# A change to a kernel

A Trainium2 kernel in Tile for eight cores. Each change is traced through the code before it is run; then its result is given, and at the end why.

## The inputs

From the reference program:

~~~python
kernel_name = 'mk_seq_postln_d1_jaxref_r8_1cb8d7'
~~~

The reference program's inputs, by name, type and shape, before any split over the cores:

~~~text
L0_attn_hidden_states: bfloat16 [4, 256, 256]
L0_attn_ln_w: bfloat16 [256]
L0_attn_ln_b: bfloat16 [256]
L0_attn_W_in: bfloat16 [256, 1288]
L0_attn_dt_bias: bfloat16 [8]
L0_attn_A_log: bfloat16 [8]
L0_attn_D: bfloat16 [8]
L0_attn_norm_w: bfloat16 [512]
L0_attn_W_out: bfloat16 [512, 256]
L0_attn_fc1_w: bfloat16 [256, 1024]
L0_attn_fc1_b: bfloat16 [1024]
L0_attn_fc2_w: bfloat16 [1024, 256]
L0_attn_fc2_b: bfloat16 [256]
L0_ffn_w_fc: bfloat16 [640, 256]
L0_ffn_w_proj: bfloat16 [256, 640]
~~~

## The kernel

This version passes the check below.

~~~python
import contextlib
import concourse.bass as bass
import concourse.tile as tile
from concourse import mybir
AF = mybir.ActivationFunctionType
OP = mybir.AluOpType
BF = mybir.dt.bfloat16
F32 = mybir.dt.float32
PSUM = bass.MemoryType.PSUM
EPS = 1e-5
def input_shard_spec():
    every = ("core_a", "core_b", "hbm")
    return {
        "L0_attn_hidden_states": (("core_a", "core_b"), None, None),
        "L0_ffn_w_fc": (every, None),
        "L0_ffn_w_proj": (every, None),
    }
def kernel(tc, ins, outs):
    nc = tc.nc
    x_in = ins["L0_attn_hidden_states"].ap()
    out = outs[0]
    V, S, G, T, Y = nc.vector, nc.scalar, nc.gpsimd, nc.tensor, nc.sync
    with contextlib.ExitStack() as st:
        sb = st.enter_context(tc.sbuf_pool(name="sb", bufs=1))
        ps = st.enter_context(tc.tile_pool(name="ps", bufs=1, space=PSUM))
        st.enter_context(tc.manual_schedule())
        def sbt(shape, dt, name):
            return sb.tile(shape, dt, name=name)
        def bank(n, name, dt=F32):
            return ps.tile([128, 512 if dt == F32 else 1024], dt, name=name, tag=f"b{n}")
        def mm(o, l, r, start=False, stop=False):
            T.matmul(o, l, r, start=start, stop=stop, skip_group_check=True)
        x2 = sbt([128, 2, 256], BF, "x2")
        W = sbt([128, 2, 776], BF, "W")
        Wz = sbt([128, 2, 512], BF, "Wz")
        F1 = sbt([128, 2, 1024], BF, "F1")
        Wo = sbt([128, 4, 256], BF, "Wo")
        F2 = sbt([128, 8, 256], BF, "F2")
        wfs = sbt([80, 256], BF, "wfs")
        wps = sbt([32, 640], BF, "wps")
        rows = sbt([128, 16], BF, "rows")
        lw = sbt([128, 128], BF, "lw")
        rowb = sbt([128, 8], BF, "rowb")
        lwb = sbt([128, 128], BF, "lwb")
        rowd = sbt([128, 256], BF, "rowd")
        w_in = ins["L0_attn_W_in"].ap().rearrange("(c p) n -> p c n", p=128)
        asum = sbt([128, 2], F32, "asum")
        asums = sbt([128, 8, 2, 2], F32, "asums")
        qf = sbt([128, 2, 8, 80], BF, "qf")
        qp = sbt([128, 8, 160], BF, "qp")
        every = sbt([128, 8, 256], BF, "every")
        V.memset(lw[:], 0.0)
        V.memset(lwb[:], 0.0)
        V.memset(rows[:], 0.0)
        V.memset(rowb[:], 0.0)
        V.memset(rowd[:], 0.0)
        Y.dma_start(out=x2[:], in_=x_in[0].rearrange("(h p) f -> p h f", p=128))
        S.dma_start(out=lw[0:2, :], in_=ins["L0_attn_ln_w"].ap().rearrange("(k p) -> k p", p=128))
        S.dma_start(out=lw[2:4, :], in_=ins["L0_attn_ln_b"].ap().rearrange("(k p) -> k p", p=128))
        S.preload_act_table_set("natural_log_exp_and_others")
        S.dma_start(out=lwb[0:4, :], in_=ins["L0_attn_norm_w"].ap().rearrange("(c p) -> c p", p=128))
        S.dma_start(out=lwb[4:12, :], in_=ins["L0_attn_fc1_b"].ap().rearrange("(k p) -> k p", p=128))
        Y.dma_start(out=wfs[:], in_=ins["L0_ffn_w_fc"].ap())
        Y.dma_start(out=W[:], in_=w_in[:, :, 512:1288])
        Y.dma_start(out=wps[:], in_=ins["L0_ffn_w_proj"].ap())
        Y.dma_start(out=Wz[:], in_=w_in[:, :, 0:512])
        Y.dma_start(out=F1[:], in_=ins["L0_attn_fc1_w"].ap().rearrange("(c p) n -> p c n", p=128))
        Y.dma_start(out=Wo[:], in_=ins["L0_attn_W_out"].ap().rearrange("(c p) n -> p c n", p=128))
        Y.dma_start(out=F2[:], in_=ins["L0_attn_fc2_w"].ap().rearrange("(c p) n -> p c n", p=128))
        onesb = sbt([128, 128], BF, "onesb")
        G.memset(onesb[:], 1.0)
        ident = sbt([128, 128], BF, "ident")
        G.affine_select(ident[:], onesb[:], pattern=[[-1, 128]], compare_op=OP.is_equal, fill=0.0,
                        base=0, channel_multiplier=1)
        G.dma_start(out=rows[0:1, 0:8], in_=ins["L0_attn_A_log"].ap().unsqueeze(0))
        G.dma_start(out=rows[0:1, 8:16], in_=ins["L0_attn_dt_bias"].ap().unsqueeze(0))
        tri = sbt([128, 128], BF, "tri")
        G.affine_select(tri[:], onesb[:], pattern=[[1, 128]], compare_op=OP.is_ge, fill=0.0,
                        base=0, channel_multiplier=-1)
        G.dma_start(out=rowb[0:1, 0:8], in_=ins["L0_attn_D"].ap().unsqueeze(0))
        G.dma_start(out=rowd[0:1, :], in_=ins["L0_attn_fc2_b"].ap().unsqueeze(0))
        half_g = G.partition_id() % 2
        cc = st.enter_context(tc.collective(replica_groups=[list(range(8))], sems=7,
                                            shared_outs=[asums[:], qf[:], qp[:], every[:]]))
        xown = sbt([128, 256], BF, "xown")
        G.tensor_copy(xown[:], x2[:, bass.ds(half_g, 1), :].rearrange("p a f -> p (a f)"))
        epst = sbt([128, 1], F32, "epst")
        V.memset(epst[:], EPS)
        tab = sbt([128, 2], F32, "tab")
        V.memset(tab[:, 0:1], 0.0)
        V.memset(tab[:, 1:2], 1.0)
        eps2 = sbt([128, 1], F32, "eps2")
        V.memset(eps2[:], 2048 * EPS)
        mhalf = sbt([128, 1], F32, "mhalf")
        V.memset(mhalf[:], -0.5)
        half_v = V.partition_id() % 2
        ident2 = sbt([128, 128], BF, "ident2")
        V.tensor_scalar(ident2[:], ident[:], 2.0, None, op0=OP.mult)
        maskn = sbt([128, 128], BF, "maskn")
        V.tensor_scalar(maskn[:], tri[:], 1.0, 30000.0, op0=OP.subtract, op1=OP.mult)
        stri = sbt([128, 128], BF, "stri")
        V.tensor_tensor(stri[:], onesb[:], tri[:], op=OP.subtract)
        sel0 = ident[:, 0:1].to_broadcast([128, 128])
        mask4 = maskn[:].unsqueeze(1).to_broadcast([128, 4, 128])
        sm = bank(0, "sm")
        seg = [bank(1 + g, f"seg{g}") for g in range(2)]
        pt = [bank(3, "ptp", BF), bank(4, "pto", BF)]
        wt = bank(5, "wt", BF)
        wb = bank(7, "wb")
        pm = bank(6, "pm")
        pA = pm[:, 256:264]
        def warm(n, b):
            for _ in range(n):
                mm(b[:], ident[:], onesb[:].unsqueeze(1).to_broadcast([128, 4, 128]), start=True, stop=True)
        warm(5, wb)
        mm(pA, sel0, rows[:, 0:8], start=True, stop=True)
        mm(seg[0][:], ident[:], mask4, start=True)
        mm(sm[:, 112:116], lw[:], ident[:, 0:4], start=True, stop=True)
        mm(seg[1][:], ident[:], mask4, start=True)
        st6 = [sbt([128, 6], F32, f"st6{t}") for t in range(2)]
        mv1 = [sbt([128, 2], F32, f"mv1{t}") for t in range(2)]
        rs1 = [sbt([128, 1], F32, f"rs1{t}") for t in range(2)]
        xn = [sbt([128, 256], BF, f"xn{t}") for t in range(2)]
        for t in range(2):
            V.bn_stats(st6[t][:], x2[:, t, :])
            V.bn_aggr(mv1[t][:], st6[t][:])
            S.activation(rs1[t][:], mv1[t][:, 1:2], AF.Ln, bias=epst[:])
            S.activation(rs1[t][:], rs1[t][:], AF.Exp, scale=-0.5)
        Apos = sbt([128, 8], F32, "Apos")
        S.activation(Apos[:], pA, AF.Exp)
        S.preload_act_table_set("softplus")
        wT = sbt([128, 320], BF, "wT")
        V.tensor_scalar(xn[0][:], x2[:, 0, :], mv1[0][:, 0:1], rs1[0][:], op0=OP.subtract, op1=OP.mult)
        lnf = sbt([128, 4], F32, "lnf")
        V.tensor_copy(lnf[:], sm[:, 112:116])
        halfm = sbt([128, 1], F32, "halfm")
        V.tensor_copy(halfm[:], tab[:, bass.ds(half_v, 1)])
        V.tensor_scalar(xn[1][:], x2[:, 1, :], mv1[1][:, 0:1], rs1[1][:], op0=OP.subtract, op1=OP.mult)
        for c in range(2):
            T.transpose(pt[0][:, c * 128:(c + 1) * 128], xn[0][:, c * 128:(c + 1) * 128], ident[:])
        for t in range(2):
            for c in range(2):
                T.transpose(pt[1][:, (t * 2 + c) * 128:(t * 2 + c + 1) * 128], xn[t][:, c * 128:(c + 1) * 128], ident[:])
        for c in range(2):
            T.transpose(wt[:, c * 80:(c + 1) * 80], wfs[:, c * 128:(c + 1) * 128], ident[0:80, 0:80])
        for c in range(5):
            T.transpose(wt[:, 160 + c * 32:192 + c * 32], wps[:, c * 128:(c + 1) * 128], ident[0:32, 0:32])
        mm(pm[:, 0:256], ident2[:], xown[:], start=True)
        pd = pm[:, 272:288]
        mm(sm[:, 48:56], sel0, rowb[:], start=True, stop=True)
        mm(pm[:, 0:256], sel0, rowd[:])
        mm(sm[:, 56:66], lwb[:], ident[:, 0:10], start=True, stop=True)
        cols = sbt([128, 18], F32, "cols")
        Db, nb = cols[:, 0:8], cols[:, 8:18]
        hso = sbt([128, 2, 128], BF, "hso")
        hsp = [sbt([128, 128], BF, f"hsp{c}") for c in range(2)]
        for c in range(2):
            V.tensor_scalar(hsp[c][:], pt[0][:, c * 128:(c + 1) * 128], lnf[:, c:c + 1], lnf[:, 2 + c:3 + c],
                            op0=OP.mult, op1=OP.add)
        S.activation(cols[:], sm[:, 48:66], AF.Copy)
        for c in range(2):
            V.tensor_scalar(hso[:, c, :], pt[1][:, bass.ds(half_v * 256 + c * 128, 128)], lnf[:, c:c + 1], lnf[:, 2 + c:3 + c],
                            op0=OP.mult, op1=OP.add)
        Wc = [sbt([128, 4, 2, 64], BF, f"Wc{c}") for c in range(2)]
        for c, eng in ((0, G), (1, G)):
            eng.tensor_copy(Wc[c][:].rearrange("p k g n -> p g k n"),
                            W[:, c, 256:768].rearrange("p (g k n) -> p g k n", g=2, k=4))
        V.tensor_copy(wT[:], wt[:, 0:320])
        V.tensor_reduce(asum[:], wt[:, 0:320].rearrange("p (w n) -> p w n", w=2), mybir.AxisListType.X, OP.add, apply_absolute_value=True)
        asp = sbt([128, 2, 2], BF, "asp")
        G.tensor_copy(asp[:, 0, :], asum[:])
        G.tensor_tensor(asp[:, 1, :], asum[:], asp[:, 0, :], op=OP.subtract)
        pxb = bank(4, "pxb")
        pxp = bank(3, "pxp")
        mm(pd[:, 0:16], sel0, rows[:, 8:16].unsqueeze(1).to_broadcast([128, 2, 8]))
        mm(pd[:, 0:8], hso[:, 0, :], W[:, 0, 768:776])
        mm(pd[:, 8:16], hsp[0][:], W[:, 0, 768:776])
        mm(pd[:, 8:16], hsp[1][:], W[:, 1, 768:776])
        mm(pd[:, 0:8], hso[:, 1, :], W[:, 1, 768:776], stop=True)
        for c in range(2):
            mm(pxb[:, 0:128], hso[:, c, :], W[:, c, 0:128], start=(c == 0))
        for c in range(2):
            mm(pxb[:, 128:256], W[:, c, 128:256], hso[:, c, :], stop=(c == 1))
        pc = bank(7, "pc")
        for k in range(4):
            for c in range(2):
                mm(pc[:, k * 128:(k + 1) * 128], Wc[c][:, k].rearrange("p g n -> p (g n)"), hso[:, c, :],
                   start=(k == 0 and c == 0), stop=(k == 3 and c == 1))
        for c in range(2):
            mm(pxp[:, 0:256], hsp[c][:], W[:, c, 0:256], start=(c == 0), stop=(c == 1))
        dt = sbt([128, 16], F32, "dt")
        S.activation(dt[:], pd[:, 0:16], AF.Softplus)
        S.preload_act_table_set("exp_and_others")
        dtA = sbt([128, 2, 8], BF, "dtA")
        V.scalar_tensor_tensor(dtA[:], dt[:].rearrange("p (t h) -> p t h", t=2), -1.0,
                               Apos[:].unsqueeze(1).to_broadcast([128, 2, 8]), op0=OP.mult, op1=OP.mult)
        dtAn = sbt([128, 8], BF, "dtAn")
        V.tensor_tensor(dtAn[:], dt[:, 0:8], Apos[:], op=OP.mult)
        mm(sm[:, 72:80], stri[:], dtA[:, 1, :], start=True, stop=True)
        xbs = sbt([128, 512], BF, "xbs")
        V.tensor_copy(xbs[:, 256:512], pxb[:, 0:256])
        ew = sbt([128, 8], F32, "ew")
        xo = xbs[:, 256:384].rearrange("p (g q) -> p g q", g=2)
        xp = xbs[:, 0:128].rearrange("p (g q) -> p g q", g=2)
        CT = sbt([128, 4, 128], BF, "CT")
        for e in range(2):
            V.tensor_copy(CT[:, 2 * e:2 * e + 2, :], pc[:, e * 256:(e + 1) * 256].rearrange("p (k i) -> p k i", k=2))
        V.tensor_copy(xbs[:, 0:256], pxp[:, 0:256])
        S.activation(ew[:], sm[:, 72:80], AF.Exp)
        wp = sbt([128, 8], F32, "wp")
        V.scalar_tensor_tensor(wp[:], dt[:, 8:16], halfm[:], ew[:], op0=OP.mult, op1=OP.mult)
        for g in range(2):
            for k in range(4):
                h = g * 4 + k
                mm(seg[g][:, k * 128:(k + 1) * 128], dtA[:, 0, h:h + 1].to_broadcast([128, 128]), tri[:])
            mm(seg[g][:], tri[:], dtAn[:, g * 4:g * 4 + 4].unsqueeze(2).to_broadcast([128, 4, 128]), stop=True)
        def headmul(eng, dst, src, sc):
            eng.tensor_tensor(dst, src.unsqueeze(2).to_broadcast([128, 2, 4, 64]),
                              sc.rearrange("p (g k) -> p g k", g=2).unsqueeze(3).to_broadcast([128, 2, 4, 64]),
                              op=OP.mult)
        th = [sbt([128, 256], BF, f"th{g}") for g in range(2)]
        xdt = sbt([128, 2, 4, 64], BF, "xdt")
        headmul(G, xdt[:], xo, dt[:, 0:8])
        xw = sbt([128, 2, 4, 64], BF, "xw")
        headmul(G, xw[:], xp, wp[:])
        pg = [bank(4, "pg0"), bank(5, "pg1")]
        L = [sbt([128, 512], BF, f"L{g}") for g in range(2)]
        M = [sbt([128, 512], BF, f"M{g}") for g in range(2)]
        for g in range(2):
            mm(pg[g][:, 0:256], xbs[g * 64:(g + 1) * 64, 384:512], CT[g * 64:(g + 1) * 64, 0:2, :], start=True)
        for g in range(2):
            mm(pg[g][:, 256:512], xbs[g * 64:(g + 1) * 64, 384:512], CT[g * 64:(g + 1) * 64, 2:4, :], stop=True)
            S.activation(L[g][:], seg[g][:], AF.Exp)
        pE = bank(7, "pE")
        for k in range(4):
            for g in range(2):
                h = g * 4 + k
                mm(pE[g * 64:(g + 1) * 64, k * 128:(k + 1) * 128], dtA[:, 0, h:h + 1].to_broadcast([128, 64]), tri[:],
                   start=(k == 0), stop=(k == 3))
        mm(pm[:, 288:292], onesb[:], asp[:].rearrange("p a w -> p (a w)"))
        E = sbt([128, 4, 128], BF, "E")
        S.activation(E[:], pE[:].rearrange("p (k i) -> p k i", k=4), AF.Exp)
        V.tensor_tensor(M[0][:], pg[0][:], L[0][:], op=OP.mult)
        asl = sbt([128, 2, 2], F32, "asl")
        V.tensor_copy(asl[:], pm[:, 288:292].rearrange("p (a w) -> p a w", a=2))
        V.tensor_tensor(M[1][:], pg[1][:], L[1][:], op=OP.mult)
        inc = cc.remote_dma_broadcast_einops(asums[:], asl[:], remote_sem=cc.sems[0], repeat="R p a f -> S p R a f")
        cc.wait_inc(cc.sems[0], inc, acquire=[asums[:]])
        Dx = sbt([128, 2, 4, 64], BF, "Dx")
        headmul(G, Dx[:], xo, Db)
        Ce = sbt([128, 4, 128], BF, "Ce")
        V.tensor_tensor(Ce[:], CT[:], E[:], op=OP.mult)
        pz = [bank(3, "pz0")[:, 0:256], sm[:, 256:512]]
        h1 = sbt([128, 8, 128], BF, "h1")
        ph = [bank(1, "ph0"), bank(2, "ph1")]
        def fc1(n):
            b, k = n // 4, n % 4
            for c in range(2):
                mm(ph[b][:, k * 128:(k + 1) * 128], F1[:, c, n * 128:(n + 1) * 128], hso[:, c, :],
                   start=(n == 0 and c == 0), stop=(k == 3 and c == 1))
        for m in range(4):
            for c in range(2):
                mm(pz[m // 2][:, (m % 2) * 128:(m % 2 + 1) * 128], Wz[:, c, m * 128:(m + 1) * 128], hso[:, c, :],
                   start=(m % 2 == 0 and c == 0), stop=(m % 2 == 1 and c == 1))
        for g in range(2):
            S.activation(th[g][:], pz[g], AF.Tanh, scale=0.5)
        S.preload_act_table_set("gelu_apprx_tanh_and_others")
        for n in range(4):
            fc1(n)
        mm(ph[1][:, 256:512], lwb[:], ident[:, 10:12].unsqueeze(2).to_broadcast([128, 2, 128]), start=True)
        pS = bank(7, "pS")
        for g in range(2):
            mm(pS[g * 64:(g + 1) * 64, 0:256], xbs[:, 128 + g * 64:192 + g * 64], xw[:, g].rearrange("p k q -> p (k q)"),
               start=True, stop=True)
        py = [bank(4, "py0"), bank(5, "py1")]
        def yt(g, k):
            return py[g][(k % 2) * 64:(k % 2 + 1) * 64, (k // 2) * 128:(k // 2 + 1) * 128]
        for g in range(2):
            for k in range(4):
                mm(yt(g, k), xdt[:, g, k, :], M[g][:, k * 128:(k + 1) * 128], start=(k < 2))
        zs = sbt([128, 512], BF, "zs")
        gss = [slice(g * 256, (g + 1) * 256) for g in range(2)]
        def gate(g):
            V.scalar_tensor_tensor(zs[:, gss[g]], th[g][:], 1.0, pz[g], op0=OP.add, op1=OP.mult)
        gate(0)
        Sp = sbt([128, 4, 64], BF, "Sp")
        V.tensor_copy(Sp[:], pS[:, 0:256].rearrange("p (k q) -> p k q", k=4))
        asr = sbt([128, 2], F32, "asr")
        V.tensor_reduce(asr[:], asums[:].rearrange("p r a w -> p w r a"), mybir.AxisListType.XY, OP.add)
        N = 640 * 256
        thr = sbt([128, 2], F32, "thr")
        am = sbt([128, 2], F32, "am")
        ffs = sbt([128, 1], F32, "ffs")
        lt = [sbt([128, 160], BF, f"lt{w}") for w in range(2)]
        ql = [sbt([128, 160], BF, f"ql{w}") for w in range(2)]
        def below(w, eng):
            eng.tensor_scalar(lt[w][:], wT[:, w * 160:(w + 1) * 160], -1.0, thr[:, w:w + 1], op0=OP.mult, op1=OP.is_gt)
        def ternary(w):
            V.scalar_tensor_tensor(ql[w][:], wT[:, w * 160:(w + 1) * 160], thr[:, w:w + 1], lt[w][:], op0=OP.is_gt,
                                   op1=OP.subtract)
        for n in range(4):
            S.activation(h1[:, n, :], ph[0][:, n * 128:(n + 1) * 128], AF.Gelu_apprx_tanh, bias=nb[:, 4 + n:5 + n])
        gate(1)
        V.tensor_scalar(thr[:], asr[:], 0.7 / N, 0.7e-5, op0=OP.mult, op1=OP.max)
        fc1(4)
        for g in range(2):
            for m in range(2):
                mm(py[g][:, m * 128:(m + 1) * 128], Dx[:, g, 2 * m:2 * m + 2, :].rearrange("p k q -> p (k q)"), ident[:])
        for g in range(2):
            gs = slice(g * 64, (g + 1) * 64)
            for k in range(4):
                mm(yt(g, k), Sp[gs, k, :], Ce[gs, k, :], stop=(k >= 2))
        fc1(5)
        fc1(6)
        fc1(7)
        yg = [sbt([128, 2, 128], BF, f"yg{g}") for g in range(2)]
        y2 = [sbt([128, 2, 128], BF, f"y2{g}") for g in range(2)]
        sq = sbt([128, 256], BF, "sq")
        sst = sbt([128, 1], F32, "sst")
        def gated(g):
            V.tensor_tensor(yg[g][:], py[g][:, 0:256].rearrange("p (m i) -> p m i", m=2),
                            zs[:, g * 256:(g + 1) * 256].rearrange("p (m i) -> p m i", m=2), op=OP.mult)
        gated(0)
        below(0, V)
        gated(1)
        ternary(0)
        V.tensor_tensor(y2[1][:], yg[1][:], yg[1][:], op=OP.mult)
        for n in (4, 5):
            S.activation(h1[:, n, :], ph[1][:, (n - 4) * 128:(n - 3) * 128], AF.Gelu_apprx_tanh, bias=nb[:, 4 + n:5 + n])
        S.activation(h1[:, 6:8, :], ph[1][:, 256:512].rearrange("p (k i) -> p k i", k=2), AF.Gelu_apprx_tanh)
        def norm_w(c):
            G.tensor_scalar(Wo[:, c, :], Wo[:, c, :], nb[:, c:c + 1], 512.0 ** 0.5, op0=OP.mult, op1=OP.mult)
        for c in range(3):
            norm_w(c)
        G.tensor_tensor(y2[0][:], yg[0][:], yg[0][:], op=OP.mult)
        norm_w(3)
        pa = bank(3, "pa")
        def out_proj(c):
            mm(pa[:, 0:256], yg[c // 2][:, c % 2, :], Wo[:, c, :], start=(c == 0), stop=(c == 3))
        def fc2(n):
            mm(pm[:, 0:256], h1[:, n, :], F2[:, n, :], stop=(n == 7))
        fc2(0)
        fc2(1)
        out_proj(0)
        fc2(2)
        out_proj(1)
        fc2(3)
        fc2(4)
        pw = bank(7, "pw")
        for c in range(2):
            mm(pw[:, 0:80], onesb[:], ql[0][:, c * 80:(c + 1) * 80], start=(c == 0), stop=(c == 1))
        qc = sbt([128, 2, 80], BF, "qc")
        V.scalar_tensor_tensor(qc[:], pw[:, 0:80].unsqueeze(1).to_broadcast([128, 2, 80]), -1.0 / 256,
                               ql[0][:].rearrange("p (c n) -> p c n", c=2), op0=OP.mult, op1=OP.add)
        pq = bank(4, "pq")
        for c in range(4):
            mm(pq[:, 0:1], y2[c // 2][:, c % 2, :], onesb[:, 0:1], start=(c == 0), stop=(c == 3))
        S.activation(sst[:], pq[:, 0:1], AF.Identity, bias=eps2[:])
        out_proj(2)
        out_proj(3)
        fc2(5)
        fc2(6)
        fc2(7)
        below(1, V)
        ternary(1)
        inc = cc.remote_dma_broadcast_einops(qf[:], qc[:], remote_sem=cc.sems[1], repeat="R p c f -> S p c R f")
        cc.wait_inc(cc.sems[1], inc, acquire=[qf[:]])
        rms = sbt([128, 1], F32, "rms")
        G.tensor_tensor(rms[:], sst[:], mhalf[:], op=OP.pow)
        inc = cc.remote_dma_broadcast_einops(qp[:], ql[1][:], remote_sem=cc.sems[2], repeat="R p f -> S p R f")
        cc.wait_inc(cc.sems[2], inc, acquire=[qp[:]])
        G.tensor_scalar(am[:], asr[:], 1.0 / N, 1e-5, op0=OP.mult, op1=OP.max)
        G.tensor_scalar(ffs[:], am[:, 0:1], am[:, 0:1], 1.0, op0=OP.mult, op1=OP.mult)
        G.tensor_tensor(ffs[:], ffs[:], am[:, 1:2], op=OP.mult)
        pasb = sbt([128, 256], F32, "pasb")
        S.activation(pasb[:], pa[:, 0:256], AF.Copy)
        wb2 = bank(0, "wb2")
        warm(2, wb2)
        vb = sbt([128, 256], BF, "vb")
        v = sbt([128, 256], F32, "v")
        vs = sbt([128, 1], F32, "vs")
        V.scalar_tensor_tensor(vb[:], pasb[:], rms[:], pm[:, 0:256], op0=OP.mult, op1=OP.add, accum_out=vs[:])
        vm = sbt([128, 1], F32, "vm")
        G.tensor_scalar(vm[:], vs[:], -1.0 / 256, None, op0=OP.mult)
        px = [bank(1, "px0", BF), bank(4, "px1", BF)]
        vbT = [sbt([128, 128], BF, f"vbT{c}") for c in range(2)]
        for c in range(2):
            T.transpose(px[c][:, 0:128], vb[:, c * 128:(c + 1) * 128], ident[:])
            V.tensor_copy(vbT[c][:], px[c][:, 0:128])
        V.scalar_tensor_tensor(v[:], pasb[:], rms[:], pm[:, 0:256], op0=OP.mult, op1=OP.add)
        ss2 = sbt([128, 1], F32, "ss2")
        rs2 = sbt([128, 1], F32, "rs2")
        S.activation(sq[:, 0:256], vb[:], AF.Square, scale=-256.0, bias=vs[:], accum_out=ss2[:])
        x1 = sbt([128, 256], F32, "x1")
        fsc = sbt([128, 1], F32, "fsc")
        G.tensor_scalar(ss2[:], ss2[:], 2.0 ** -24, EPS, op0=OP.mult, op1=OP.add)
        G.tensor_tensor(rs2[:], ss2[:], mhalf[:], op=OP.pow)
        G.tensor_scalar(fsc[:], rs2[:], rs2[:], ffs[:], op0=OP.mult, op1=OP.mult)
        G.tensor_scalar(x1[:], v[:], vm[:], rs2[:], op0=OP.add, op1=OP.mult)
        parts = [(0, 2), (2, 4), (4, 5)]
        h2 = [sbt([128, b - a, 128], BF, f"h2{a}") for a, b in parts]
        r2 = [sbt([128, b - a, 128], BF, f"r2{a}") for a, b in parts]
        pf = [bank(2, "pf0"), bank(5, "pf1"), bank(0, "pf2")]
        for i, (a, b) in enumerate(parts):
            for c in range(2):
                for n in range(a, b):
                    mm(pf[i][:, (n - a) * 128:(n - a + 1) * 128], qf[:, c].rearrange("p r f -> p (r f)")[:, n * 128:(n + 1) * 128],
                       vbT[c][:], start=(n == a and c == 0), stop=(n == b - 1 and c == 1))
        def pfv(i):
            a, b = parts[i]
            return pf[i][:, 0:(b - a) * 128].rearrange("p (a b) -> p a b", a=b - a)
        S.activation(r2[1][:], pfv(1), AF.Relu)
        S.activation(h2[1][:], r2[1][:], AF.Square)
        S.preload_act_table_set("natural_log_exp_and_others")
        V.tensor_scalar(r2[0][:], pfv(0), 0.0, None, op0=OP.max)
        V.tensor_tensor(h2[0][:], r2[0][:], r2[0][:], op=OP.mult)
        V.tensor_scalar(r2[2][:], pfv(2), 0.0, None, op0=OP.max)
        V.tensor_tensor(h2[2][:], r2[2][:], r2[2][:], op=OP.mult)
        pz2 = bank(7, "pz2")
        for i in (0, 1, 2):
            a, b = parts[i]
            for n in range(a, b):
                mm(pz2[:, 0:256], h2[i][:, n - a, :], qp[:, :, n * 32:(n + 1) * 32], start=(n == 0), stop=(n == 4))
        v2 = sbt([128, 256], F32, "v2")
        V.scalar_tensor_tensor(v2[:], pz2[:, 0:256], fsc[:], x1[:], op0=OP.mult, op1=OP.add)
        st3 = sbt([128, 6], F32, "st3")
        V.bn_stats(st3[:], v2[:])
        mv3 = sbt([128, 2], F32, "mv3")
        V.bn_aggr(mv3[:], st3[:])
        rs3 = sbt([128, 1], F32, "rs3")
        S.activation(rs3[:], mv3[:, 1:2], AF.Ln, bias=epst[:])
        S.activation(rs3[:], rs3[:], AF.Exp, scale=-0.5)
        mine = sbt([128, 256], BF, "mine")
        vc = sbt([128, 256], BF, "vc")
        V.tensor_scalar(vc[:], v2[:], mv3[:, 0:1], None, op0=OP.subtract)
        V.tensor_scalar(mine[:], vc[:], rs3[:], None, op0=OP.mult)
        outp = out.rearrange("b (h p) f -> p (b h) f", p=128)
        cuts = [0, 30, 62, 95, 128]
        pieces = [slice(a, b) for a, b in zip(cuts, cuts[1:])]
        incs = [cc.remote_dma_broadcast_einops(every[rs], mine[rs, :], remote_sem=cc.sems[3 + p], repeat="R p f -> S p R f")
                for p, rs in enumerate(pieces)]
        for p, rs in enumerate(pieces):
            cc.wait_inc(cc.sems[3 + p], incs[p], acquire=[every[rs]])
            (S, Y)[p % 2].dma_start(out=outp[rs, 1:8, :], in_=every[rs, 1:8, :])
            if p == 0:
                G.dma_start(out=outp[:, 0, :], in_=mine[:])
~~~

## The check

Each version is built for the chip and then run in the instruction-level simulator with its race detector on. The run must end, and the outputs must be finite and agree with the reference within bounds. A version can fail by a data race, a semaphore race, a deadlock, NaN or inf, wrong values, a read of memory that it has not written, or a refusal by the build. The simulator fills memory that was never written with NaN and refuses most reads of bytes that still belong to an earlier tile. Tile gives a tile its slot at its first write; tiles of one tag take their slots in the order in which the code first writes them, while other ready work may be reordered; a deadlock over slots is found when the kernel is built.

## Change 1, to the kernel above

~~~diff
--- before.py
+++ after.py
@@ -80,7 +80,7 @@
         G.dma_start(out=rowb[0:1, 0:8], in_=ins["L0_attn_D"].ap().unsqueeze(0))
         G.dma_start(out=rowd[0:1, :], in_=ins["L0_attn_fc2_b"].ap().unsqueeze(0))
         half_g = G.partition_id() % 2
-        cc = st.enter_context(tc.collective(replica_groups=[list(range(8))], sems=7,
+        cc = st.enter_context(tc.collective(replica_groups=[list(range(8))], sems=8,
                                             shared_outs=[asums[:], qf[:], qp[:], every[:]]))
         xown = sbt([128, 256], BF, "xown")
         G.tensor_copy(xown[:], x2[:, bass.ds(half_g, 1), :].rearrange("p a f -> p (a f)"))
@@ -363,8 +363,9 @@
         fc2(7)
         below(1, V)
         ternary(1)
-        inc = cc.remote_dma_broadcast_einops(qf[:], qc[:], remote_sem=cc.sems[1], repeat="R p c f -> S p c R f")
-        cc.wait_inc(cc.sems[1], inc, acquire=[qf[:]])
+        for c, sem in enumerate((1, 7)):
+            inc = cc.remote_dma_broadcast_einops(qf[:, c], qc[:, c, :], remote_sem=cc.sems[sem], repeat="R p f -> S p R f")
+            cc.wait_inc(cc.sems[sem], inc, acquire=[qf[:, c]])
         rms = sbt([128, 1], F32, "rms")
         G.tensor_tensor(rms[:], sst[:], mhalf[:], op=OP.pow)
         inc = cc.remote_dma_broadcast_einops(qp[:], ql[1][:], remote_sem=cc.sems[2], repeat="R p f -> S p R f")
@@ -379,7 +380,10 @@
         vb = sbt([128, 256], BF, "vb")
         v = sbt([128, 256], F32, "v")
         vs = sbt([128, 1], F32, "vs")
-        V.scalar_tensor_tensor(vb[:], pasb[:], rms[:], pm[:, 0:256], op0=OP.mult, op1=OP.add, accum_out=vs[:])
+        vsh = [sbt([128, 1], F32, f"vs{c}") for c in range(2)]
+        for c in range(2):
+            cs = slice(c * 128, (c + 1) * 128)
+            V.scalar_tensor_tensor(vb[:, cs], pasb[:, cs], rms[:], pm[:, cs], op0=OP.mult, op1=OP.add, accum_out=vsh[c][:])
         vm = sbt([128, 1], F32, "vm")
         G.tensor_scalar(vm[:], vs[:], -1.0 / 256, None, op0=OP.mult)
         px = [bank(1, "px0", BF), bank(4, "px1", BF)]
@@ -387,6 +391,8 @@
         for c in range(2):
             T.transpose(px[c][:, 0:128], vb[:, c * 128:(c + 1) * 128], ident[:])
             V.tensor_copy(vbT[c][:], px[c][:, 0:128])
+            if c == 0:
+                V.tensor_tensor(vs[:], vsh[0][:], vsh[1][:], op=OP.add)
         V.scalar_tensor_tensor(v[:], pasb[:], rms[:], pm[:, 0:256], op0=OP.mult, op1=OP.add)
         ss2 = sbt([128, 1], F32, "ss2")
         rs2 = sbt([128, 1], F32, "rs2")
@@ -401,8 +407,8 @@
         h2 = [sbt([128, b - a, 128], BF, f"h2{a}") for a, b in parts]
         r2 = [sbt([128, b - a, 128], BF, f"r2{a}") for a, b in parts]
         pf = [bank(2, "pf0"), bank(5, "pf1"), bank(0, "pf2")]
-        for i, (a, b) in enumerate(parts):
-            for c in range(2):
+        for c in range(2):
+            for i, (a, b) in enumerate(parts):
                 for n in range(a, b):
                     mm(pf[i][:, (n - a) * 128:(n - a + 1) * 128], qf[:, c].rearrange("p r f -> p (r f)")[:, n * 128:(n + 1) * 128],
                        vbT[c][:], start=(n == a and c == 0), stop=(n == b - 1 and c == 1))
~~~

### Trace

1. Hunks in order.
 (a) `sems=7` becomes `sems=8`: one more collective semaphore.
 (b) The single broadcast of `qc` into `qf` on `cc.sems[1]` becomes two, `qf[:, c]` from `qc[:, c, :]`, on `cc.sems[1]` and `cc.sems[7]`.
 (c) The one `scalar_tensor_tensor` that wrote `vb` and `vs` (through `accum_out`) becomes two, over columns 0:128 and 128:256, whose accumulators are the new tiles `vs0` and `vs1` (`vsh`).
 (d) A `V.tensor_tensor` that writes `vs` from `vsh[0]` and `vsh[1]` is put inside the transpose loop, at c == 0.
 (e) The `pf` matmul loop has `c` outside and `i` inside; banks 2, 5 and 0.

2. Hunk (a) and the indices. Uses are `cc.sems[0]` (asums), 1 and 7 (qf halves), 2 (qp), and `cc.sems[3 + p]` for p = 0..3, which gives 3, 4, 5, 6. All of 0..7 are used, one transfer each, and 8 are declared. Could two in-flight transfers share a semaphore? The tuple `(1, 7)` meets none of 3..6, so no increments mix.

3. Hunk (b), shapes. `qf` is [128, 2, 8, 80], so `qf[:, c]` is [128, 8, 80]. `qc[:, c, :]` is [128, 80]. The pattern "R p f -> S p R f" matches [p, R, f] with R = 8, the same form that `qp[:]` [128, 8, 160] takes from `ql[1][:]` [128, 160]. Trip c = 0 writes elements 0..639 of each partition's row, trip c = 1 writes 640..1279; these are disjoint. Each has its own wait, with `acquire=[qf[:, c]]`, and the two together cover the whole tile. The readers are `qf[:, c].rearrange("p r f -> p (r f)")`, each inside one acquired half. The Python name `inc` is rebound per trip and consumed by the wait directly after, so no stale value is used. `qf[:]` remains in `shared_outs`. The source `qc` is written in full by one Vector instruction before the loop. This hunk holds on the printed lines.

4. Hunk (c), operands. For c = 0, `cs` = 0:128; for c = 1, 128:256. Each instruction reads `pasb[:, cs]` from SBUF, `rms[:]` as a pointer scalar and `pm[:, cs]` from PSUM. The Trainium skill's PSUM page permits a Vector instruction one tensor input from PSUM, and only `pm` is in PSUM here. The output `vb[:, cs]` is bf16 in SBUF, and `vsh[c][:]` is fp32 [128, 1], a legal accumulator as `vs[:]` was. `pm` columns 0:256 are complete after `fc2(7)` with stop, and the reads stay within them. So `vb` is wholly written, and `vs0`, `vs1` hold the half sums. The tile `vs`, however, is no longer written by this statement: `accum_out=vs[:]` is gone.

5. Who writes `vs`, and before which read? Following the code down from hunk (c):
 - `vs = sbt([128, 1], F32, "vs")` only names the tile.
 - the two `scalar_tensor_tensor` instructions write `vb`, `vs0`, `vs1`.
 - `G.tensor_scalar(vm[:], vs[:], -1.0 / 256, None, op0=OP.mult)` reads `vs`.
 - then `px` and `vbT` are named; trip c = 0 transposes and copies `vbT[0]`.
 - only then `V.tensor_tensor(vs[:], vsh[0][:], vsh[1][:], op=OP.add)` writes `vs`.
 Thus the Pool read precedes the sole write in code order. No `memset` of `vs` appears anywhere, and nothing else names it as an output.

6. Could the tracking put the add ahead of the Pool read? Dependencies are taken from the order in which the code makes accesses. At the Pool instruction there is no earlier writer of `vs`, so there is no read-after-write edge and no wait on the add. When the add is met afterwards, the recorded relation is write-after-read: the Vector add must stay behind the Pool read. The order that is enforced is therefore the wrong one, and `tc.manual_schedule()` at the top gives no ground for moving the add above it. The tile also has no earlier write that would give it its slot by the time of the read. Whether the builder or the simulator speaks first about that is not in the printed lines; either way, the access is a read of bytes never written under that name.

7. What follows if the read were let through? The bytes of `vs` are NaN-filled, so `vm` would be NaN, `G.tensor_scalar(x1[:], v[:], vm[:], rs2[:], ...)` would make `x1` NaN, and `v2` and the output after it. That NaN is a consequence of the read in step 5. There is no data race here: the pair on `vs` is ordered, only in the wrong direction.

8. Other reader of `vs`: `S.activation(sq[:, 0:256], vb[:], AF.Square, scale=-256.0, bias=vs[:], accum_out=ss2[:])` stands after the loop, behind the add, so it would take the true sum. Its values agree with the former ones up to fp32 rounding. The add itself has two SBUF inputs, both starting at partition 0, so the quadrant hazard does not apply.

9. Hunk (d), neighbours. The add sits on Vector between the copies of `vbT[0]` and `vbT[1]`. Both of its inputs were written by the earlier Vector instructions, and Tile supplies the waits. The transposes read `vb` halves that are written. Banks 1 and 4 go to `px0` and `px1` as before.

10. Hunk (e), accumulation. For c = 0: i = 0 writes bank 2, n = 0 with start and n = 1 without; i = 1 writes bank 5, n = 2 start and n = 3; i = 2 writes bank 0, n = 4 start. For c = 1 all five add, with stop at n = 1, 3, 4. Does a start clear another open group's bits? The PSUM page limits the clearing to the bank that is written, and each of the three banks gets one start. Inside bank 2, n = 1 at c = 0 finds cleared bits and overwrites columns 128:256; at c = 1 it adds. Sums are the same. Tags b2, b5 and b0 each gain no new tile, so slot order within a tag is not altered.

11. Weighing. Semaphores, broadcast shapes, the accumulator split and the matmul reorder hold. The fault is the Pool read of `vs` for `vm`, ahead of the only write of that tile, certain on every schedule since the tracked order keeps the write behind it. NaN in the output would come only later, through `vm` and `x1`. The forecast is a failure as a read of memory never written, with a smaller chance that it is reported as NaN or by the builder.

Verdict before the run: it reads memory that it has not written, or goes out of bounds (chance of passing: 3 in 100).

### Result

The version read memory that it had not written, or went out of bounds.

~~~text
concourse.bass_interp.WorkerFailure: Worker process crashed during simulation: 1 (exit code 1), 2 (exit code 1), 3 (exit code 1), 4 (exit code 1), 5 (exit code 1), 6 (exit code 1), 7 (exit code 1), 8 (exit code 1)
Worker 1 raised RuntimeError: Attempt to read data for sbuf tensor vs_479 (id: 95) accessed memory that's uninitialized
(The other workers' errors are in this exception's `raised`, and on stderr.)
~~~

## Trying a fix

Step 5 found it: `vs_479`, uninitialized in the message of worker 1, the only one quoted, is the `vs` that Pool reads for `vm` before the add writes it. The `vm` line must follow the add; moving it keeps the add between the two `vbT` copies, as the change intended.

~~~diff
--- before.py
+++ after.py
@@ -386,5 +386,4 @@
             V.scalar_tensor_tensor(vb[:, cs], pasb[:, cs], rms[:], pm[:, cs], op0=OP.mult, op1=OP.add, accum_out=vsh[c][:])
         vm = sbt([128, 1], F32, "vm")
-        G.tensor_scalar(vm[:], vs[:], -1.0 / 256, None, op0=OP.mult)
         px = [bank(1, "px0", BF), bank(4, "px1", BF)]
         vbT = [sbt([128, 128], BF, f"vbT{c}") for c in range(2)]
@@ -394,4 +393,5 @@
             if c == 0:
                 V.tensor_tensor(vs[:], vsh[0][:], vsh[1][:], op=OP.add)
+        G.tensor_scalar(vm[:], vs[:], -1.0 / 256, None, op0=OP.mult)
         V.scalar_tensor_tensor(v[:], pasb[:], rms[:], pm[:, 0:256], op0=OP.mult, op1=OP.add)
         ss2 = sbt([128, 1], F32, "ss2")
~~~

The add now precedes both readers of `vs`, the Pool instruction for `vm` and the `Square` activation, so each gets a true read-after-write wait. No Pool instruction lies between the old and new places, and `vm` is first used later, by `x1`. No tile or space is added. The remaining risk is a fault hidden behind the crash, in the split `qf` broadcasts or the reordered `pf` matmuls; both look sound, so a pass is likely. Chance of passing: 90 in 100.

The patched version passed the check.

The run confirms that moving the one line closes the unwritten read and that no other fault was hidden behind it in the simulator; the patched version was not run on a chip. The patch cures the fault: `vm` now gets the sum of both halves. It gives up no part of the change. Placing the add before the old `vm` line would also do, but would move the add ahead of the first `vbT` copy. The split broadcasts and the reordered `pf` loop passed only together.

## Why change 1 failed

Of the writes of its tile, a read takes a dependency only on those that the code makes before it; a write met later that overlaps the read has to follow it. The first half comes from the refusal of unwritten memory together with the code's order. Before the change, the single `scalar_tensor_tensor` with `accum_out=vs[:]` stood above the Pool line and protected it.

By the code, nothing on a chip makes Pool wait for the sum either, so `vm` would come from whatever those bytes hold, and `x1` with it (not run).

The trace in hindsight. The forecast before the first run was right, by the true cause. Steps 5 and 6 decided it, and both hold. Rechecked: eight semaphores, indices 0 to 7, are each used by one transfer; the `qf` halves cover elements 0..639 and 640..1279; each of banks 2, 5 and 0 gets one start from the `pf` loop. Step 6 left open whether builder or simulator would speak first; the message shows the simulator. Step 7's NaN path was not run. The patched version keeps the split broadcast, the two accumulators and the reordered `pf` loop, so its pass supports steps 2 to 4 and 8 to 10 in the simulator.

To carry over. When a change moves the write of a tile from one instruction to a later one, such as an `accum_out` replaced by an add of partial sums, check that every reader that needs the new value stands after the new write in code order.
